# A change to a kernel

A Trainium2 kernel in raw Bass. Each change is traced through the code before it is run; then its result is given, and at the end why.

## The inputs

From the reference program:

~~~python
kernel_name = 'mk_flamingo_gated_d2_seqx_r8_6e9c35'
~~~

The reference program's inputs, by name, type and shape:

~~~text
x: float32 [8, 128, 512]
ctx_4096: float32 [8, 128, 512]
mask_BxSxS2_bk0: bool [8, 128, 128]
g_xattn: float32 [2]
g_ffn: float32 [2]
L0_ffn_A_w: float32 [512, 512]
L0_ffn_B_w: float32 [512, 512]
L0_ffn_Wq_w: float32 [16, 512]
L0_ffn_keys: float32 [64, 16]
L1_xattn_position_bias: float32 [32, 128, 128]
L1_xattn_ln_weight: float32 [512]
L1_xattn_w_q: float32 [4096, 512]
L1_xattn_w_k: float32 [4096, 512]
L1_xattn_w_v: float32 [4096, 512]
L1_xattn_w_out: float32 [512, 4096]
L1_ffn_w1: int32 [5504, 64]
L1_ffn_s1: float32 [11008]
L1_ffn_w2: int32 [5504, 64]
L1_ffn_s2: float32 [11008]
L1_ffn_w3: int32 [5504, 64]
L1_ffn_s3: float32 [11008]
~~~

## The kernel

This version passes the check below. Parts that the changes do not touch are left out, as marked.

~~~python
from contextlib import ExitStack
import concourse.bass as bass
import concourse.mybir as mybir
F32 = mybir.dt.float32
F32R = mybir.dt.float32r
I32 = mybir.dt.int32
U8 = mybir.dt.uint8
ALU = mybir.AluOpType
ACT = mybir.ActivationFunctionType
AX = mybir.AxisListType
P = 128
B = 8
D = 512
DC = D // P
T = B * P
HALF = T // 2
HB = B // 2
NE, RANK, TOPK, RD = 64, 8, 16, 16
LORA_SCALE = 32 / TOPK
HEADS, DH = 32, 128
PAIRS = HEADS // 2
# ... lines 22 to 26 left out
FAR = 1e30
LOWEST = -3.0e38
TAKEN = -1.0e38
QK0, QK1, WV, WO = range(4)
BLK = 1024
(LN1_T, SIM, CONTEXT, LN2_T, ROUTE, EXPERTS, GATED_T, MIX, LN3_T) = range(9)
ORDER = [(LN1_T, 0), (LN1_T, 1), (SIM, 0), (SIM, 1), (CONTEXT, 0), (CONTEXT, 1), (LN2_T, 0), (ROUTE, 0),
         (LN2_T, 1), (ROUTE, 1), (EXPERTS, 0), (EXPERTS, 1), (GATED_T, 0), (GATED_T, 1), (MIX, 0),
         (MIX, 1), (LN3_T, 0), (LN3_T, 1)]
def gated_layers(nc, x, ctx, ctxT, mask, small, norm_w, wq_r, keysT, ab, weights, bias, words, scales, out):
    with ExitStack() as stack:
        def sb(name, shape, dt=F32):
            return stack.enter_context(nc.sbuf_tensor(name, shape, dt))
        def sem(name):
            return stack.enter_context(nc.semaphore(name))
        psum = stack.enter_context(nc.psum_tensor("psum", [P, 8, 512], F32))
        PS = [psum[:, i, :] for i in range(8)]
        X = sb("X", [P, B, D])
# ... lines 45 to 52 stand in the diff
        ident = sb("ident", [P, P])
        par = sb("par", [P, 4])
        gate = sb("gate", [P, 4])
        wqr, kyT = XN[0:RD, 6, :], XN[0:RD, 7, 0:NE]
        stat = sb("stat", [P, B, 6])
        mv = sb("mv", [P, B, 2])
        vareps = sb("vareps", [P, B])
        mhalf = sb("mhalf", [P, B])
        rstd = sb("rstd", [P, B])
        nmr = sb("nmr", [P, B])
        rms = sb("rms", [P, B])
        negmax = sb("negmax", [P, B])
        esum = sb("esum", [P, B])
        rsum = sb("rsum", [P, B])
        top = sb("top", [P, B, 16])
        keep = sb("keep", [P, B])
# ... lines 69 to 72 left out
        def cut(t, at, *dims):
            n = 1
            for d in dims:
                n *= d
            v = t[:, at:at + n]
            if len(dims) == 2:
                v = v.rearrange("p (a b) -> p a b", a=dims[0])
            if len(dims) == 3:
                v = v.rearrange("p (a b c) -> p a b c", a=dims[0], b=dims[1])
            return v
        c_hi, c_lo = cut(R, 0, B, D), cut(R, 4096, B, D)
        zT_hi, zT_lo = cut(R, 0, DC, T), cut(R, 4096, DC, T)
# ... lines 85 to 91 stand in the diff
                return R[:, at:at + 1024]
            return part
        v_hi, v_lo = cut(R, 0, B, 256), cut(R, 2048, B, 256)
        at_hi, at_lo = cut(R, 4096, 2, T), cut(R, 6144, 2, T)
        w_hi = [R[:, 8192:9216], R[:, 12288:13312], R[:, 10240:11264], R[:, 14336:15360]]
        w_lo = [R[:, 9216:10240], R[:, 13312:14336], R[:, 11264:12288], R[:, 15360:16384]]
        q_hi, q_lo = R[:, 16384:16896], R[:, 16896:17408]
        kk = cut(R, 17408, HB, 2 * P)
# ... lines 100 to 105 left out
        V_FILLS = {0: (0, 1), 2: (6, 7)}
# ... lines 107 to 115 left out
        def half(h):
            return range(HB * h, HB * h + HB)
        def hid_bank(t, m):
            return (2 * t + m + 1) % 4
        f_hi, f_lo = R[:, 8192:8192 + CHUNK], R[:, 8192 + CHUNK:8192 + 2 * CHUNK]
        h_hi, h_lo = R[:, 0:1024], R[:, 1024:2048]
        rawT, rawC = cut(RAW1, 0, DC, T), cut(RAW2, 0, B, D)
        madd = cut(RAW2, 0, B, P)
        bm = [cut(RAW2, 1024, HB, P), cut(RAW2, 1536, HB, P)]
        S2 = cut(RAW2, 2048, HB, P)
        E = cut(RAW2, 2560, HB, P)
# ... lines 127 to 133 stand in the diff
        fd = RAW2[:, 1024:1024 + CHUNK]
        nw = RAW2[:, 3584:4096]
        ld_x = [sem("ld_x0"), sem("ld_x1")]
# ... lines 137 to 143 stand in the diff
        rms_in, rms_ready, y_ready = sem("rms_in"), sem("rms_ready"), sem("y_ready")
        filled = sem("filled")
        drained = sem("drained")
        hi0 = sem("hi0")
        max0, exp0, p_hi0 = sem("max0"), sem("exp0"), sem("p_hi0")
        gate_max, gate_exp, zg_ready = sem("gate_max"), sem("gate_exp"), sem("zg_ready")
        v0 = sem("v0")
        rsum_ready = sem("rsum_ready")
        mask_ready = sem("mask_ready")
        w_hi_s = [sem(f"w_hi{i}") for i in range(4)]
        w_ready = [sem(f"w_ready{i}") for i in range(4)]
        qk_done, qk_hi_s, qk_lo_s = sem("qk_done"), sem("qk_hi"), sem("qk_lo")
        sc_done, bm_ready, bm_free = sem("sc_done"), sem("bm_ready"), sem("bm_free")
        bm_summed = sem("bm_summed")
        max_s, nmx_s, exp_s, rs_s, p_s = (sem(n) for n in ("max_s", "nmx_s", "exp_s", "rs_s", "p_s"))
        pt_done, pt_hi_s, pt_lo_s = sem("pt_done"), sem("pt_hi"), sem("pt_lo")
        pv_done, pv_summed = sem("pv_done"), sem("pv_summed")
        at_hi_s, at_lo_s = sem("at_hi"), sem("at_lo")
        fill_done, v_hi_s, fill_free = sem("fill_done"), sem("v_hi"), sem("fill_free")
        ld_f, deq_s, f13_hi, f13_ready, f2_hi, f2_ready = (
            sem(n) for n in ("ld_f", "deq_s", "f13_hi", "f13_ready", "f2_hi", "f2_ready"))
        ab_done, silu_s, h_s, h_hi_s, h_lo_s = (
            sem(n) for n in ("ab_done", "silu_s", "h_s", "h_hi", "h_lo"))
        o_done, o_free = sem("o_done"), sem("o_free")
        stored = sem("stored")
# ... lines 169 to 174 stand in the diff
        def _(sp):
            sp.dma_start(par[:], small).then_inc(ld_small, 16)
            sp.dma_start(wqr, wq_r).then_inc(ld_small, 16)
            sp.dma_start(kyT, keysT).then_inc(ld_small, 16)
            for h in range(2):
                sp.dma_start(X[:, HB * h:HB * h + HB, :],
# ... lines 181 to 199 stand in the diff
                sp.wait_ge(mask_ready, 1)
                sp.wait_ge(bm_ready, n * 4)
                sp.dma_start(bias_t, bias[bass.ds(n, 1)]).then_inc(ld_bias, 16)
            def load_chunk(j):
                sp.dma_start(fw, words[j]).then_inc(ld_f, 16)
                sp.dma_start(fs, scales[j]).then_inc(ld_f, 16)
            for k in range(4):
                sp.wait_ge(w_ready[k], PAIRS)
            load_chunk(0)
            with sp.Fori(1, HC) as j:
                sp.wait_ge(w_ready[WO], PAIRS)
                sp.wait_ge(deq_s, j * 7)
                load_chunk(bass.ds(j, 1))
            for b in range(B):
                sp.wait_ge(o_free, 4 + B * (HC - 1) + b + 1)
                sp.dma_start(out[b], X[:, b, :]).then_inc(stored, 16)
            sp.wait_ge(stored, 16 * B)
        @block.gpsimd
        def _(pool):
            pool.memset(ident[:], 0.0).then_inc(ident_ready, 1)
            pool.memset(mhalf[:], -0.5).then_inc(ident_ready, 1)
# ... lines 221 to 228 stand in the diff
                for h in range(2):
                    o = slice(HB * h, HB * h + HB)
# ... lines 231 to 241 stand in the diff
                                   ALU.subtract).then_inc(w_ready[k], 1)
            weight_lo(WV, 0)
            weight_lo(QK0, 0)
            for h in range(2):
                o = slice(HB * h, HB * h + HB)
                pool.wait_ge(stats_ready, 5 + h)
                pool.tensor_tensor(rstd[:, o], vareps[:, o], mhalf[:, o], ALU.pow).then_inc(rstd_ready, 1)
# ... lines 249 to 254 stand in the diff
                for u in range(4):
                    h, t = unit(u)
                    pool.wait_ge(bm_free, i * 4 + (u + 1))
                    pool.tensor_tensor(bm[u % 2], madd[:, HB * t:HB * t + HB, :],
                                       bias_t[:, h:h + 1, :].broadcast_to([P, HB, P]),
                                       ALU.add).then_inc(bm_ready, 1)
# ... lines 261 to 281 left out
        def _(act):
            def copy(o, i, **k):
                return act.activation(o, i, ACT.Copy, **k)
            act.wait_ge(ld_small, 48)
            act.activation(gate[:], par[:], ACT.Tanh).then_inc(gates_ready, 1)
            def normalise(n, h):
                act.wait_ge(nmr_ready, 2 * n - 1 + h)
                for b in range(HB * h, HB * h + HB):
                    act.activation(XN[:, b, :], X[:, b, :], ACT.Identity, bias=nmr[:, b:b + 1],
# ... lines 291 to 320 stand in the diff
            for h in range(2):
                normalise(2, h)
                for b in range(HB * h, HB * h + HB):
                    hi_T(grp(LN2_T, b), b, xT_hi)
            for b in range(B):
                act.wait_ge(gate_max, b + 1)
                act.activation(eg[:, b, :], sc0[:, b, :], ACT.Exp, bias=negmax[:, b:b + 1]).then_inc(gate_exp, 1)
            for b in range(B):
                hi_T(grp(GATED_T, b), b, zT_hi)
            def weight_hi(k, n):
                act.wait_ge(ld_w[k], n * 16 + 16)
# ... lines 332 to 340 stand in the diff
                copy(pT_hi, PS[2].rearrange("p (a b) -> p a b", a=HB)).then_inc(pt_hi_s, 1)
            def attended(i, u):
                h, t = unit((u - 1) % 4)
                act.wait_ge(pv_summed, i * 4 + u)
                copy(at_hi[:, h, HALF * t:HALF * t + HALF].rearrange("p (a b) -> p a b", a=HB), E
                     ).then_inc(at_hi_s, 1)
            def pair(i, first=False, last=False):
                def value(k):
                    act.wait_ge(fill_done, fills(i, k, first))
# ... lines 350 to 355 stand in the diff
                    if u > 0 or not first:
                        pT(i, u)
                    if u == 0:
                        weight_hi(QK1, i)
                    elif u == 2:
                        weight_hi(WO, i)
                    elif u == 3 and not last:
                        weight_hi(QK0, i + 1)
                    act.wait_ge(qk_done, i * 8 + (2 * u + 2))
# ... lines 365 to 371 stand in the diff
                        exped = act.activation(E[:, b, :], S2[:, b, :], ACT.Exp, bias=u_nmx[:, b:b + 1],
                                               accum_out=u_sum[:, b:b + 1])
                    exped.then_inc(exp_s, 1)
                    if u == 3 and not last:
# ... lines 376 to 381 stand in the diff
            pair(PAIRS - 1, last=True)
            pT(PAIRS, 0)
            attended(PAIRS, 0)
            def split_13(n):
                act.wait_ge(deq_s, n * 7 + 7)
                copy(f_hi[:, 0:2 * DC * P], fd[:, 0:2 * DC * P]).then_inc(f13_hi, 1)
            def split_2(n):
                copy(f_hi[:, 2 * DC * P:CHUNK], fd[:, 2 * DC * P:CHUNK]).then_inc(f2_hi, 1)
# ... lines 390 to 397 left out
            def chunk(j, more):
                for t in range(2):
                    act.wait_ge(ab_done, j * 4 + (2 * t + 1))
                    act.activation(hbuf[t], PS[hid_bank(t, 0)], ACT.Silu).then_inc(silu_s, 1)
                    act.wait_ge(h_s, j * 2 + (t + 1))
                    copy(h_hi[:, HALF * t:HALF * t + HALF], hbuf[t]).then_inc(h_hi_s, 1)
# ... lines 404 to 412 left out
        def _(dve):
            own = [0]
            def step(ins):
                own[0] += 1
                return ins.then_inc(v0, 1)
            def settle():
                dve.wait_ge(v0, own[0])
            def sub(o, a, b):
                return dve.tensor_tensor(o, a, b.bitcast(F32), ALU.subtract)
            his = [0]
# ... lines 423 to 429 stand in the diff
                for b in half(h):
                    step(dve.bn_stats(stat[:, b, :], X[:, b, :]))
                settle()
                for b in half(h):
                    step(dve.bn_aggr(mv[:, b, :], stat[:, b, :]))
                settle()
                dve.tensor_scalar(vareps[:, o], mv[:, o, 1], EPS, None, ALU.add).then_inc(stats_ready, 1)
            def norm_shift(n, h):
                o = slice(HB * h, HB * h + HB)
                dve.wait_ge(rstd_ready, 2 * n - 1 + h)
                dve.scalar_tensor_tensor(nmr[:, o], mv[:, o, 0], -1.0, rstd[:, o], ALU.mult, ALU.mult
                                         ).then_inc(nmr_ready, 1)
            for h in range(2):
                dve.wait_ge(ld_x[h], 16)
                norm_stats(h)
                norm_shift(1, h)
            dve.wait_ge(hi0, 1)
            his[0] = 1
# ... lines 448 to 458 stand in the diff
            for h in range(2):
# ... lines 460 to 469 stand in the diff
            def add_in(g, b, k):
                dve.wait_ge(filled, g + 1)
                dve.scalar_tensor_tensor(X[:, b, :], PS[g % 8], gate[:, k:k + 1], X[:, b, :],
                                         ALU.mult, ALU.add).then_inc(drained, 1)
            def add_half_and_norm(stage, h, k, n):
                for b in half(h):
                    add_in(grp(stage, b), b, k)
                    if h == 1 and b == HB + 1:
                        norm_shift(n, 0)
                dve.wait_ge(drained, grp(stage, HB * h + HB - 1) + 1)
                norm_stats(h)
# ... lines 481 to 493 stand in the diff
                for b in half(h):
                    step(dve.max(top[:, b, 0:8], sc0[:, b, :]))
                settle()
                for b in half(h):
                    dve.tensor_scalar(negmax[:, b:b + 1], top[:, b, 0:1], -1.0, None, ALU.mult).then_inc(gate_max, 1)
                for b in half(h):
                    step(dve.match_replace(sc1[:, b, :], top[:, b, 0:8], sc0[:, b, :], LOWEST))
                settle()
                for b in half(h):
# ... lines 503 to 518 left out
                for b in half(h):
                    dve.wait_ge(filled, grp(EXPERTS, b) + 1)
                    dve.tensor_tensor(XN[:, b, :].rearrange("p (e r) -> p e r", e=NE),
                                      PS[grp(EXPERTS, b) % 8].rearrange("p (e r) -> p e r", e=NE),
                                      eg[:, b, :].rearrange("p (e o) -> p e o", o=1).broadcast_to([P, NE, RANK]),
                                      ALU.mult).then_inc(drained, 1)
            for b in range(B):
                lo_T(grp(GATED_T, b), b, zT_hi, zT_lo)
            def rms_input(h):
                o = slice(HB * h, HB * h + HB)
                settle()
                step(dve.tensor_tensor(vareps[:, o], mv[:, o, 1], rstd[:, o], ALU.mult))
                settle()
# ... lines 532 to 568 stand in the diff
                w2 = fw[:, 2 * DC * P:CHUNK].rearrange("p (m r) -> p r m", r=4)
                for k in range(5):
                    part = fw[:, W13] if k == 0 else w2[:, k - 1, :]
# ... lines 572 to 575 left out
                dve.tensor_tensor(fd[:, W13], fw[:, W13], fs[:, W13], ALU.mult).then_inc(deq_s, 1)
                dve.tensor_tensor(fd[:, 2 * DC * P:CHUNK], fw[:, 2 * DC * P:CHUNK], fs[:, 2 * DC * P:CHUNK],
                                  ALU.mult).then_inc(deq_s, 1)
            def pT(i, u):
                dve.wait_ge(pt_hi_s, i * 4 + u)
                sub(pT_lo, PS[2].rearrange("p (a b) -> p a b", a=HB), pT_hi).then_inc(pt_lo_s, 1)
            def attended(i, u):
# ... lines 583 to 585 left out
                dve.tensor_reduce(E, sc.rearrange("p b (s q) -> p b q s", s=2), AX.X, ALU.add).then_inc(pv_summed, 1)
# ... lines 587 to 589 left out
            def add_out(i, k, first=False):
                n = k + 2 if k < 6 else k - 8
                dve.wait_ge(fill_done, fills(i, k, first))
                dve.scalar_tensor_tensor(X[:, n, :], PS[fill_bank(i, k, first)], gate[:, 1:2], X[:, n, :],
                                         ALU.mult, ALU.add).then_inc(fill_free, 1)
            def pair(i, first=False, last=False):
                def value(k):
                    n = k if k < 2 else k - 4
                    dve.wait_ge(v_hi_s, i * 4 + (n + 1))
                    sub(v_lo[:, 2 * n:2 * n + 2, :], PS[fill_bank(i, k, first)].rearrange("p (a b) -> p a b", a=2),
                        v_hi[:, 2 * n:2 * n + 2, :]).then_inc(fill_free, 1)
                def maxima(u):
                    dve.wait_ge(sc_done, i * 4 + (u + 1))
                    dve.wait_ge(bm_ready, i * 4 + (u + 1))
                    dve.tensor_tensor(bm[u % 2], sc[:, :, P:2 * P], bm[u % 2], ALU.add).then_inc(bm_summed, 1)
                    dve.wait_ge(mask_ready, 1)
# ... lines 606 to 611 left out
                    dve.tensor_scalar(u_nmx[:], u_max[:], -1.0, None, ALU.mult).then_inc(nmx_s, 1)
                    dve.sem_inc(bm_free, 1)
                def normed(u):
                    t = unit(u)[1]
                    dve.wait_ge(exp_s, i * 4 + (u + 1))
                    dve.reciprocal(u_rs[:], u_sum[:]).then_inc(rs_s, 1)
                    dve.wait_ge(rs_s, i * 8 + (2 * u + 1))
                    dve.tensor_tensor(u_rs[:], u_rs[:], keep[:, HB * t:HB * t + HB], ALU.mult).then_inc(rs_s, 1)
# ... lines 620 to 632 stand in the diff
                    for k in outs[0:1]:
                        add_out(i, k, first)
# ... lines 635 to 647 stand in the diff
            pair(PAIRS - 1, last=True)
            pT(PAIRS, 0)
            dve.wait_ge(fill_free, 3 + 12 * PAIRS - 4)
            norm_stats(0)
            attended(PAIRS, 0)
            norm_shift(4, 0)
# ... lines 654 to 663 left out
            def hidden(j, t):
                dve.wait_ge(silu_s, j * 2 + (t + 1))
                dve.wait_ge(ab_done, j * 4 + (2 * t + 2))
                dve.tensor_tensor(hbuf[t], PS[hid_bank(t, 1)], hbuf[t], ALU.mult).then_inc(h_s, 1)
            def hidden_lo(j, t):
                dve.wait_ge(h_hi_s, j * 2 + (t + 1))
                at = slice(HALF * t, HALF * t + HALF)
                sub(h_lo[:, at], hbuf[t], h_hi[:, at]).then_inc(h_lo_s, 1)
            def chunk(j, more):
# ... lines 673 to 680 left out
                for n in range(B):
                    dve.wait_ge(o_done, j * 8 + (n + 1))
                    dve.scalar_tensor_tensor(X[:, n, :], PS[4 + n % 4], gate[:, 3:4], X[:, n, :],
                                             ALU.mult, ALU.add).then_inc(o_free, 1)
# ... lines 685 to 688 left out
        def _(pe):
            def split_mm(o, wh, wl, mh, ml, first, last):
                pe.matmul(o, wh, mh, start=first, stop=False)
                pe.matmul(o, wh, ml, start=False, stop=False)
                return pe.matmul(o, wl, mh, start=False, stop=last)
# ... lines 694 to 704 stand in the diff
                last = pe.matmul(PS[0][:, c * NE:(c + 1) * NE], wqr[:, c * P:(c + 1) * P], kyT,
                                 start=True, stop=True)
            last.then_inc(filled, 1)
            pe.wait_ge(ident_ready, 3)
            def product(g, ps, b, src_hi, src_lo, m_hi, m_lo):
                t = slice(b * P, (b + 1) * P)
# ... lines 711 to 756 stand in the diff
                for b in range(HB):
                    last = pe.transpose(PS[2][:, b * P:(b + 1) * P], E[:, b, :], ident[:])
                last.then_inc(pt_done, 1)
            def attend(i, u, first=False):
                h, t = unit((u - 1) % 4)
                v = slice(h * DH, (h + 1) * DH)
                pe.wait_ge(pt_lo_s, i * 4 + u)
                if h == 0:
                    pe.wait_ge(fill_free, 3 + fills(i, V_FILLS[2 * t][1], first))
                for b in range(HB):
                    n = HB * t + b
                    pe.matmul(sc[:, b, :], v_hi[:, n, v], pp[:, b, :], start=True, stop=False)
                    last = pe.matmul(sc[:, b, :], v_lo[:, n, v], pp[:, b, :], start=False, stop=True)
                last.then_inc(pv_done, 1)
            def output_tile(i, k, h, first=False):
# ... lines 772 to 776 left out
                last = split_mm(PS[fill_bank(i, k, first)], at_hi[:, h, t], at_lo[:, h, t], w_hi[WO][:, w],
                                w_lo[WO][:, w], h == 0, h == 1)
                if h == 1:
                    last.then_inc(fill_done, 1)
            def pair(i, first=False):
                def project(u, s):
                    h, half_ = unit(u)
                    hi, lo = (xT_hi, xT_lo) if s == 0 else (cT_hi, cT_lo)
                    t = slice(HALF * half_, HALF * half_ + HALF)
                    for c in range(DC):
                        w = slice((s * DC + c) * P, (s * DC + c + 1) * P)
                        last = split_mm(PS[s], w_hi[h][:, w], w_lo[h][:, w], hi[:, c, t], lo[:, c, t],
                                        c == 0, c == DC - 1)
                    last.then_inc(qk_done, 1)
                def value(k, part):
                    a, cs = part // 2, range(DC // 2 * (part % 2), DC // 2 * (part % 2 + 1))
                    n = 2 * (k if k < 2 else k - 4) + a
                    if part == 0:
                        pe.wait_ge(fill_free, fills(i, k, first))
                    t = slice(n * P, (n + 1) * P)
                    for c in cs:
                        w = slice(c * 256, (c + 1) * 256)
                        last = split_mm(PS[fill_bank(i, k, first)][:, a * 256:(a + 1) * 256], cT_hi[:, c, t],
                                        cT_lo[:, c, t], w_hi[WV][:, w], w_lo[WV][:, w], c == 0, c == DC - 1)
                    if part == 3:
                        last.then_inc(fill_done, 1)
                def scores(u):
# ... lines 804 to 806 left out
                    for b in range(HB):
                        t = slice(b * P, (b + 1) * P)
                        pe.matmul(sc[:, b, :], q_hi[:, t], kk[:, b, :], start=True, stop=False)
                        last = pe.matmul(sc[:, b, :], q_lo[:, t], kk[:, b, :], start=False, stop=True)
                    last.then_inc(sc_done, 1)
                def row_fills(u, eighth):
                    if u in V_FILLS:
# ... lines 814 to 823 stand in the diff
                    if u > 0 or not first:
                        attend(i, u, first)
                    if u == 0:
                        pe.wait_ge(w_ready[WV], i + 1)
                    if u == 1 and not first:
                        pe.wait_ge(at_lo_s, i * 4)
# ... lines 830 to 840 stand in the diff
            transpose_p(PAIRS, 0)
            attend(PAIRS, 0)
# ... lines 843 to 847 left out
            for b in half(0):
                pe.wait_ge(xn_ready, 3 * B + b + 1)
                transpose_tile(LN4 + b, b)
            pe.wait_ge(drained, LN4 + HB)
            pe.sem_inc(o_free, 4)
            def hidden(j, t):
                at = slice(HALF * t, HALF * t + HALF)
                for m in range(2):
                    for c in range(DC):
                        w = slice((m * DC + c) * P, (m * DC + c + 1) * P)
                        last = split_mm(PS[hid_bank(t, m)], f_hi[:, w], f_lo[:, w], xT_hi[:, c, at],
                                        xT_lo[:, c, at], c == 0, c == DC - 1)
                    last.then_inc(ab_done, 1)
# ... lines 861 to 872 left out
            for b in half(1):
                pe.wait_ge(xn_ready, 3 * B + b + 1)
                transpose_tile(LN4 + b, b)
            pe.wait_ge(drained, LN4 + B)
# ... lines 877 to 883 left out
def _layouts(np, a):
# ... lines 885 to 899 left out
    bias = a["L1_xattn_position_bias"].reshape(PAIRS, 2, P, P).transpose(0, 2, 1, 3)
# ... lines 901 to 940 left out
~~~

## The check

Each version is built for the chip and then run in the instruction-level simulator with its race detector on. The run must end, and the outputs must be finite and agree with the reference within bounds. A version can fail by a data race, a semaphore race, a deadlock, NaN or inf, wrong values, a read of memory that it has not written, or a refusal by the build. The simulator fills memory that was never written with NaN and refuses most reads of bytes that still belong to an earlier tile.

## Change 1, to the kernel above

~~~diff
--- before.py
+++ after.py
@@ -45,8 +45,8 @@
         XN = sb("XN", [P, B, D])
         xT_hi = sb("xT_hi", [P, DC, T], F32R)
         xT_lo = sb("xT_lo", [P, DC, T], F32R)
-        cT_hi = sb("cT_hi", [P, DC, T], F32R)
-        cT_lo = sb("cT_lo", [P, DC, T], F32R)
+        cT = sb("cT", [P, 2, DC, T], F32R)
+        cT_hi, cT_lo = cT[:, 0], cT[:, 1]
         RAW1 = sb("RAW1", [P, 4096])
         RAW2 = sb("RAW2", [P, 4096])
         R = sb("R", [P, 19456], F32R)
@@ -85,7 +85,8 @@
         a_hi, a_lo = cut(R, 8192, DC, D), cut(R, 10240, DC, D)
         b_hi, b_lo = cut(R, 12288, DC, D), cut(R, 14336, DC, D)
         p_hi, p_lo = cut(R, 16384, B, P), cut(R, 17408, B, P)
-        g_hi, g_lo = cut(R, 18432, DC, NE), cut(R, 18688, DC, NE)
+        g = cut(R, 18432, 2, DC, NE)
+        g_hi, g_lo = g[:, 0], g[:, 1]
         def ab_part(half):
             def part(c):
                 at = (8192, 12288)[c // 2] + 2048 * half + 1024 * (c % 2)
@@ -127,7 +128,8 @@
         bias_t = cut(RAW2, 3072, 2, P)
         mask8 = RAW2[:, 3328:3584].bitcast(U8).rearrange("p (b k) -> p b k", b=B)
         sc0, sc1, eg = cut(RAW2, 2048, B, NE), cut(RAW2, 2560, B, NE), cut(RAW2, 1024, B, NE)
-        e0 = XN
+        e0, s0 = XN[:, :, 0:P], XN[:, :, P:2 * P]
+        y0 = cut(RAW2, 1024, HB, D)
         hbuf = [RAW2[:, 2560:3072], RAW2[:, 0:512]]
         fw = RAW1[:, 0:CHUNK + SHIFTS].bitcast(I32)
         fs = RAW1[:, 2048:2048 + CHUNK]
@@ -137,7 +139,9 @@
         ld_small, ld_ctxT, ld_ctx, ld_ab, ld_mask, ld_bias = (
             sem(n) for n in ("ld_small", "ld_ctxT", "ld_ctx", "ld_ab", "ld_mask", "ld_bias"))
         ld_w = [sem(f"ld_w{i}") for i in range(4)]
-        ident_ready, const_hi, const_lo = sem("ident_ready"), sem("const_hi"), sem("const_lo")
+        ident_ready = sem("ident_ready")
+        const_hi, const_hi_v, const_lo_v, const_lo = (
+            sem(n) for n in ("const_hi", "const_hi_v", "const_lo_v", "const_lo"))
         gates_ready = sem("gates_ready")
         stats_ready, rstd_ready, nmr_ready, xn_ready = (
             sem(n) for n in ("stats_ready", "rstd_ready", "nmr_ready", "xn_ready"))
@@ -169,6 +173,8 @@
         def grp(stage, b):
             return 1 + HB * ORDER.index((stage, b // HB)) + b % HB
         LAST0 = grp(LN3_T, B - 1)
+        def bank(g):
+            return (7, 2)[(g - grp(LN3_T, HB)) % 2] if grp(LN3_T, HB) <= g <= LAST0 else g % 8
         LN4 = LAST0 + 1
         block = stack.enter_context(nc.Block())
         @block.sync
@@ -181,19 +187,20 @@
                              x[HB * h:HB * h + HB].rearrange("b p d -> p b d")).then_inc(ld_x[h], 16)
             sp.dma_start(rawT, ctxT.rearrange("(c p) t -> p c t", p=P)).then_inc(ld_ctxT, 16)
             sp.dma_start(rawC, ctx.rearrange("b p d -> p b d")).then_inc(ld_ctx, 16)
-            sp.wait_ge(const_lo, DC)
+            sp.wait_ge(const_lo_v, DC)
             sp.dma_start(RAW1[:, :], ab).then_inc(ld_ab, 16)
-            sp.wait_ge(const_lo, 2 * DC)
+            sp.wait_ge(const_lo_v, DC + 2)
+            sp.wait_ge(const_lo, 2)
             sp.dma_start(mask8, mask.rearrange("b q k -> q b k")).then_inc(ld_mask, 16)
             sp.dma_start(nw, norm_w).then_inc(ld_mask, 16)
             sp.dma_start(bias_t, bias[0]).then_inc(ld_bias, 16)
-            sp.wait_ge(const_lo, 3 * DC)
+            sp.wait_ge(const_lo, 2 + DC)
             for k in (WV, QK0, QK1, WO):
                 sp.dma_start(RAW1[:, k * BLK:(k + 1) * BLK],
                              weights[0, :, k * BLK:(k + 1) * BLK]).then_inc(ld_w[k], 16)
             with sp.Fori(1, PAIRS) as n:
                 for k in (WV, QK0, QK1, WO):
-                    sp.wait_ge(const_lo, 3 * DC)
+                    sp.wait_ge(const_lo, 2 + DC)
                     sp.wait_ge(w_ready[k], n)
                     sp.dma_start(RAW1[:, k * BLK:(k + 1) * BLK],
                                  weights[bass.ds(n, 1), :, k * BLK:(k + 1) * BLK]).then_inc(ld_w[k], 16)
@@ -221,8 +228,8 @@
             pool.wait_ge(ident_ready, 2)
             pool.affine_select(out=ident[:], in_=ident[:], compare_op=ALU.not_equal, fill=1.0, base=0,
                                pattern=[[-1, P]], channel_multiplier=1).then_inc(ident_ready, 1)
-            def const_lows(first, hi, lo, raw):
-                for c in range(DC):
+            def const_lows(first, chunks, hi, lo, raw):
+                for c in chunks:
                     pool.wait_ge(const_hi, first + c + 1)
                     pool.tensor_tensor(lo(c), raw(c), hi(c).bitcast(F32), ALU.subtract).then_inc(const_lo, 1)
             def inverse_root(n):
@@ -231,11 +238,10 @@
                     pool.wait_ge(stats_ready, 2 * n - 1 + h)
                     pool.tensor_tensor(rstd[:, o], vareps[:, o], mhalf[:, o], ALU.pow).then_inc(rstd_ready, 1)
             inverse_root(1)
-            const_lows(0, lambda c: cT_hi[:, c, :], lambda c: cT_lo[:, c, :], lambda c: rawT[:, c, :])
-            const_lows(DC, lambda c: c_hi[:, 2 * c:2 * c + 2, :], lambda c: c_lo[:, 2 * c:2 * c + 2, :],
+            const_lows(2, (2, 3), lambda c: c_hi[:, 2 * c:2 * c + 2, :], lambda c: c_lo[:, 2 * c:2 * c + 2, :],
                        lambda c: rawC[:, 2 * c:2 * c + 2, :])
-            const_lows(2 * DC, ab_part(0), ab_part(1), lambda c: RAW1[:, c * 1024:(c + 1) * 1024])
             inverse_root(2)
+            const_lows(2 + DC, range(DC), ab_part(0), ab_part(1), lambda c: RAW1[:, c * 1024:(c + 1) * 1024])
             def weight_lo(k, n):
                 pool.wait_ge(w_hi_s[k], n + 1)
                 pool.tensor_tensor(w_lo[k], RAW1[:, k * BLK:(k + 1) * BLK], w_hi[k].bitcast(F32),
@@ -249,6 +255,7 @@
                 pool.wait_ge(rms_in, 1 + h)
                 pool.tensor_tensor(rms[:, o], vareps[:, o], mhalf[:, o], ALU.pow).then_inc(rms_ready, 1)
             pool.wait_ge(mask_ready, 1)
+            pool.wait_ge(filled, grp(LN3_T, HB - 1) + 1)
             pool.sem_inc(bm_free, 2)
             def pair(i, more):
                 pool.wait_ge(ld_bias, i * 16 + 16)
@@ -291,30 +298,35 @@
                                    scale=rstd[:, b:b + 1]).then_inc(xn_ready, 1)
             def hi_T(g, b, dst):
                 act.wait_ge(filled, g + 1)
-                copy(dst[:, :, b * P:(b + 1) * P], PS[g % 8].rearrange("p (c t) -> p c t", c=DC)
+                copy(dst[:, :, b * P:(b + 1) * P], PS[bank(g)].rearrange("p (c t) -> p c t", c=DC)
                      ).then_inc(hi0, 1)
             act.wait_ge(filled, 1)
             normalise(1, 0)
             copy(g_hi, PS[0][:, 0:DC * NE].rearrange("p (c e) -> p c e", c=DC)).then_inc(hi0, 1)
             for b in range(HB):
                 hi_T(grp(LN1_T, b), b, xT_hi)
-            act.wait_ge(ld_ctxT, 16)
-            for c in range(DC):
-                copy(cT_hi[:, c, :], rawT[:, c, :]).then_inc(const_hi, 1)
             normalise(1, 1)
             for b in range(HB, B):
                 hi_T(grp(LN1_T, b), b, xT_hi)
-            act.wait_ge(ld_ctx, 16)
-            for c in range(DC):
-                copy(c_hi[:, 2 * c:2 * c + 2, :], rawC[:, 2 * c:2 * c + 2, :]).then_inc(const_hi, 1)
+            act.wait_ge(ld_ctxT, 16)
+            for c in range(2):
+                copy(cT_hi[:, c, :], rawT[:, c, :]).then_inc(const_hi, 1)
+            def ctx_hi(cs):
+                act.wait_ge(ld_ctx, 16)
+                for c in cs:
+                    copy(c_hi[:, 2 * c:2 * c + 2, :], rawC[:, 2 * c:2 * c + 2, :]).then_inc(const_hi, 1)
             for h in range(2):
-                for b in range(HB * h, HB * h + HB):
+                for b in half(h):
                     act.wait_ge(max0, b + 1)
-                    act.activation(e0[:, b, 0:P], PS[grp(SIM, b) % 8][:, 0:P], ACT.Exp, bias=negmax[:, b:b + 1],
+                    act.activation(e0[:, b, :], s0[:, b, :], ACT.Exp, bias=negmax[:, b:b + 1],
                                    scale=float(P) ** -0.5, accum_out=esum[:, b:b + 1]).then_inc(exp0, 1)
-                for b in range(HB * h, HB * h + HB):
+                if h == 0:
+                    ctx_hi((0, 1))
+                for b in half(h):
                     act.wait_ge(rsum_ready, b + 1)
-                    copy(p_hi[:, b, :], e0[:, b, 0:P], scale=rsum[:, b:b + 1]).then_inc(p_hi0, 1)
+                    copy(p_hi[:, b, :], e0[:, b, :], scale=rsum[:, b:b + 1]).then_inc(p_hi0, 1)
+                if h == 0:
+                    ctx_hi((2, 3))
             act.wait_ge(ld_ab, 16)
             for c in range(DC):
                 copy(ab_part(0)(c), RAW1[:, c * 1024:(c + 1) * 1024]).then_inc(const_hi, 1)
@@ -332,9 +344,8 @@
                 copy(w_hi[k], RAW1[:, k * BLK:(k + 1) * BLK]).then_inc(w_hi_s[k], 1)
             weight_hi(WV, 0)
             weight_hi(QK0, 0)
-            for h in range(2):
-                normalise(3, h)
-            for b in range(B):
+            normalise(3, 0)
+            for b in half(0):
                 hi_T(grp(LN3_T, b), b, xT_hi)
             def pT(i, u):
                 act.wait_ge(pt_done, i * 4 + u)
@@ -350,6 +361,9 @@
                     n = k if k < 2 else k - 4
                     copy(v_hi[:, 2 * n:2 * n + 2, :], PS[fill_bank(i, k, first)].rearrange("p (a b) -> p a b", a=2)
                          ).then_inc(v_hi_s, 1)
+                if first:
+                    value(V_FILLS[0][0])
+                    normalise(3, 1)
                 for u in range(4):
                     act.wait_ge(qk_done, i * 8 + (2 * u + 1))
                     copy(q_hi, PS[0]).then_inc(qk_hi_s, 1)
@@ -365,7 +379,7 @@
                     copy(k_hi, PS[1].rearrange("p (a b) -> p a b", a=HB)).then_inc(qk_hi_s, 1)
                     if u > 0 or not first:
                         attended(i, u)
-                    if u in V_FILLS:
+                    if u in V_FILLS and not (first and u == 0):
                         value(V_FILLS[u][0])
                     act.wait_ge(nmx_s, i * 4 + (u + 1))
                     for b in range(HB):
@@ -376,6 +390,9 @@
                         weight_hi(WV, i + 1)
                     if u in V_FILLS:
                         value(V_FILLS[u][1])
+                    if first and u == 0:
+                        for b in half(1):
+                            hi_T(grp(LN3_T, b), b, xT_hi)
             pair(0, first=True)
             with act.Fori(1, PAIRS - 1) as i:
                 pair(i)
@@ -423,7 +440,7 @@
             def lo_T(g, b, hi, lo):
                 his[0] += 1
                 dve.wait_ge(hi0, his[0])
-                sub(lo[:, :, b * P:(b + 1) * P], PS[g % 8].rearrange("p (c t) -> p c t", c=DC),
+                sub(lo[:, :, b * P:(b + 1) * P], PS[bank(g)].rearrange("p (c t) -> p c t", c=DC),
                     hi[:, :, b * P:(b + 1) * P]).then_inc(drained, 1)
             def norm_stats(h):
                 o = slice(HB * h, HB * h + HB)
@@ -448,11 +465,24 @@
             sub(g_lo, PS[0][:, 0:DC * NE].rearrange("p (c e) -> p c e", c=DC), g_hi).then_inc(drained, 1)
             for b in range(B):
                 lo_T(grp(LN1_T, b), b, xT_hi, xT_lo)
+                if b == HB - 1:
+                    dve.wait_ge(ld_ctxT, 16)
+                    for c in (2, 3):
+                        dve.tensor_copy(cT_hi[:, c, :], rawT[:, c, :]).then_inc(const_hi_v, 1)
+                    for c in (2, 3):
+                        dve.wait_ge(const_hi_v, c - 1)
+                        sub(cT_lo[:, c, :], rawT[:, c, :], cT_hi[:, c, :]).then_inc(const_lo_v, 1)
+            for c in range(2):
+                dve.wait_ge(const_hi, c + 1)
+                sub(cT_lo[:, c, :], rawT[:, c, :], cT_hi[:, c, :]).then_inc(const_lo_v, 1)
             scale0 = float(P) ** -0.5
             for h in range(2):
                 for b in half(h):
                     dve.wait_ge(filled, grp(SIM, b) + 1)
-                    step(dve.tensor_reduce(esum[:, b:b + 1], PS[grp(SIM, b) % 8][:, 0:P], AX.X, ALU.max))
+                    step(dve.tensor_reduce(s0[:, b, :], PS[grp(SIM, b) % 8][:, 0:2 * P].rearrange(
+                        "p (s k) -> p k s", s=2), AX.X, ALU.add))
+                    settle()
+                    step(dve.tensor_reduce(esum[:, b:b + 1], s0[:, b, :], AX.X, ALU.max))
                     settle()
                     dve.tensor_scalar(negmax[:, b:b + 1], esum[:, b:b + 1], -scale0, None, ALU.mult
                                       ).then_inc(max0, 1)
@@ -460,10 +490,15 @@
                 for b in half(h):
                     dve.wait_ge(exp0, b + 1)
                     dve.reciprocal(rsum[:, b:b + 1], esum[:, b:b + 1]).then_inc(rsum_ready, 1)
+                if h == 0:
+                    for c in range(2):
+                        dve.wait_ge(const_hi, 2 + c + 1)
+                        sub(c_lo[:, 2 * c:2 * c + 2, :], rawC[:, 2 * c:2 * c + 2, :],
+                            c_hi[:, 2 * c:2 * c + 2, :]).then_inc(const_lo_v, 1)
                 for b in half(h):
                     dve.wait_ge(rsum_ready, b + 1)
                     dve.wait_ge(p_hi0, b + 1)
-                    dve.scalar_tensor_tensor(p_lo[:, b, :], e0[:, b, 0:P], rsum[:, b:b + 1],
+                    dve.scalar_tensor_tensor(p_lo[:, b, :], e0[:, b, :], rsum[:, b:b + 1],
                                              p_hi[:, b, :].bitcast(F32), ALU.mult, ALU.subtract
                                              ).then_inc(drained, 1)
             dve.wait_ge(gates_ready, 1)
@@ -481,13 +516,14 @@
             for h in range(2):
                 add_half_and_norm(CONTEXT, h, 0, 2)
             norm_shift(2, 1)
-            dve.wait_ge(const_lo, 2 * DC)
+            dve.wait_ge(const_lo, 2)
             for h in range(2):
                 for b in half(h):
                     lo_T(grp(LN2_T, b), b, xT_hi, xT_lo)
                 for b in half(h):
                     dve.wait_ge(filled, grp(ROUTE, b) + 1)
-                    dve.tensor_copy(sc0[:, b, :], PS[grp(ROUTE, b) % 8][:, 0:NE]).then_inc(drained, 1)
+                    dve.tensor_reduce(sc0[:, b, :], PS[grp(ROUTE, b) % 8][:, 0:2 * NE].rearrange(
+                        "p (s e) -> p e s", s=2), AX.X, ALU.add).then_inc(drained, 1)
             for h in range(2):
                 o = slice(HB * h, HB * h + HB)
                 dve.wait_ge(drained, grp(ROUTE, HB * h + HB - 1) + 1)
@@ -532,37 +568,37 @@
                 step(dve.tensor_tensor(vareps[:, o], vareps[:, o], rstd[:, o], ALU.mult))
                 settle()
                 dve.tensor_scalar(vareps[:, o], vareps[:, o], EPS, None, ALU.add).then_inc(rms_in, 1)
-            def attention_input(h):
-                for b in half(h):
-                    dve.wait_ge(xn_ready, 2 * B + b + 1)
-                    step(dve.scalar_tensor_tensor(X[:, b, :], XN[:, b, :], gate[:, 1:2], X[:, b, :],
-                                                  ALU.mult, ALU.add))
-                settle()
-                dve.wait_ge(rms_ready, 1 + h)
-                for b in half(h):
-                    dve.scalar_tensor_tensor(XN[:, b, :], XN[:, b, :], rms[:, b:b + 1], nw, ALU.mult, ALU.mult
-                                             ).then_inc(y_ready, 1)
+            def attention_residual(b):
+                step(dve.scalar_tensor_tensor(X[:, b, :], XN[:, b, :], gate[:, 1:2], X[:, b, :],
+                                              ALU.mult, ALU.add))
+            def attention_input(b):
+                dve.scalar_tensor_tensor(y0[:, b, :] if b < HB else XN[:, b, :], XN[:, b, :], rms[:, b:b + 1], nw,
+                                         ALU.mult, ALU.mult).then_inc(y_ready, 1)
+            dve.wait_ge(ld_mask, 32)
+            dve.tensor_scalar(madd, mask8, -1.0, FAR, ALU.add, ALU.mult).then_inc(mask_ready, 1)
+            step(dve.tensor_reduce(keep[:], mask8, AX.X, ALU.max))
             for b in half(0):
                 add_in(grp(MIX, b), b, 2)
             dve.wait_ge(drained, grp(MIX, HB - 1) + 1)
             norm_stats(0)
-            dve.wait_ge(ld_mask, 32)
-            for b in half(1):
-                add_in(grp(MIX, b), b, 2)
-                if b == HB:
-                    norm_shift(3, 0)
-                    rms_input(0)
+            add_in(grp(MIX, 4), 4, 2)
+            norm_shift(3, 0)
+            rms_input(0)
+            add_in(grp(MIX, 5), 5, 2)
+            dve.wait_ge(xn_ready, 2 * B + HB)
+            dve.wait_ge(rms_ready, 1)
             attention_input(0)
+            attention_input(1)
+            add_in(grp(MIX, 6), 6, 2)
+            attention_input(2)
+            attention_input(3)
+            add_in(grp(MIX, 7), 7, 2)
             dve.wait_ge(drained, grp(MIX, B - 1) + 1)
             norm_stats(1)
+            for b in half(0):
+                lo_T(grp(LN3_T, b), b, xT_hi, xT_lo)
             norm_shift(3, 1)
             rms_input(1)
-            attention_input(1)
-            dve.tensor_scalar(madd, mask8, -1.0, FAR, ALU.add, ALU.mult).then_inc(mask_ready, 1)
-            step(dve.tensor_reduce(keep[:], mask8, AX.X, ALU.max))
-            for b in range(B):
-                lo_T(grp(LN3_T, b), b, xT_hi, xT_lo)
-            settle()
             def dequantise(n):
                 dve.wait_ge(ld_f, n * 32 + 32)
                 W13 = slice(0, 2 * DC * P)
@@ -620,13 +656,26 @@
                     dve.wait_ge(rs_s, i * 8 + (2 * u + 2))
                     dve.tensor_tensor(E, E, u_rs[:].rearrange("p (a o) -> p a o", o=1).broadcast_to([P, HB, P]),
                                       ALU.mult).then_inc(p_s, 1)
+                if first:
+                    value(V_FILLS[0][0])
+                    dve.wait_ge(xn_ready, 3 * B)
+                    for b in half(1):
+                        attention_residual(b)
+                    dve.wait_ge(rms_ready, 2)
+                    settle()
                 for u in range(4):
                     dve.wait_ge(qk_hi_s, i * 8 + (2 * u + 1))
                     sub(q_lo, PS[0], q_hi).then_inc(qk_lo_s, 1)
+                    if first and u == 0:
+                        attention_input(4)
+                        attention_input(5)
                     if u > 0 or not first:
                         pT(i, u)
                     dve.wait_ge(qk_hi_s, i * 8 + (2 * u + 2))
                     sub(k_lo, PS[1].rearrange("p (a b) -> p a b", a=HB), k_hi).then_inc(qk_lo_s, 1)
+                    if first and u == 0:
+                        attention_input(6)
+                        attention_input(7)
                     if u > 0 or not first:
                         attended(i, u)
                     outs = [] if first and u == 1 else list(O_FILLS.get(u, []))
@@ -635,13 +684,19 @@
                     maxima(u)
                     for k in outs[1:2]:
                         add_out(i, k, first)
-                    if u in V_FILLS:
+                    if u in V_FILLS and not (first and u == 0):
                         value(V_FILLS[u][0])
                     normed(u)
                     for k in outs[2:4]:
                         add_out(i, k, first)
                     if u in V_FILLS:
                         value(V_FILLS[u][1])
+                    if first and u == 0:
+                        for b in half(1):
+                            lo_T(grp(LN3_T, b), b, xT_hi, xT_lo)
+                        for b in half(0):
+                            attention_residual(b)
+                        settle()
             pair(0, first=True)
             with dve.Fori(1, PAIRS - 1) as i:
                 pair(i)
@@ -694,11 +749,13 @@
             def claim(g):
                 if g >= 8:
                     pe.wait_ge(drained, g - 7)
-                return PS[g % 8]
-            def transpose_tile(g, b):
+                if grp(LN3_T, HB + 2) <= g <= LAST0:
+                    pe.wait_ge(drained, g - 1)
+                return PS[bank(g)]
+            def transpose_tile(g, b, src=XN):
                 ps = claim(g)
                 for c in range(DC):
-                    last = pe.transpose(ps[:, c * P:(c + 1) * P], XN[:, b, c * P:(c + 1) * P], ident[:])
+                    last = pe.transpose(ps[:, c * P:(c + 1) * P], src[:, b, c * P:(c + 1) * P], ident[:])
                 last.then_inc(filled, 1)
             pe.wait_ge(ld_small, 48)
             for c in range(DC):
@@ -711,46 +768,52 @@
                 for c in range(DC):
                     last = split_mm(ps, src_hi[:, c, t], src_lo[:, c, t], m_hi(c), m_lo(c), c == 0, c == DC - 1)
                 last.then_inc(filled, 1)
+            def both_halves(g, ps, b, m):
+                t = slice(b * P, (b + 1) * P)
+                for c in range(DC):
+                    pe.matmul(ps, xT_hi[:, c, t], m(c), start=c == 0, stop=False)
+                    last = pe.matmul(ps, xT_lo[:, c, t], m(c), start=False, stop=c == DC - 1)
+                last.then_inc(filled, 1)
             for stage, h in ORDER:
                 if (stage, h) == (SIM, 0):
-                    pe.wait_ge(const_lo, DC)
+                    pe.wait_ge(const_lo_v, DC)
                 if (stage, h) == (CONTEXT, 0):
-                    pe.wait_ge(const_lo, 2 * DC)
+                    pe.wait_ge(const_lo_v, DC + 2)
+                if (stage, h) == (CONTEXT, 1):
+                    pe.wait_ge(const_lo, 2)
                 if (stage, h) == (EXPERTS, 0):
-                    pe.wait_ge(const_lo, 3 * DC)
+                    pe.wait_ge(const_lo, 2 + DC)
                 for b in range(HB * h, HB * h + HB):
-                    g = grp(stage, b)
+                    f = grp(stage, b)
                     t = slice(b * P, (b + 1) * P)
                     if stage == LN1_T:
                         pe.wait_ge(xn_ready, b + 1)
-                        transpose_tile(g, b)
+                        transpose_tile(f, b)
                     elif stage == SIM:
                         pe.wait_ge(drained, grp(LN1_T, b) + 1)
-                        product(g, claim(g)[:, 0:P], b, xT_hi, xT_lo, lambda c: cT_hi[:, c, t],
-                                lambda c: cT_lo[:, c, t])
+                        both_halves(f, claim(f)[:, 0:2 * P], b, lambda c: cT[:, :, c, t])
                     elif stage == CONTEXT:
                         pe.wait_ge(drained, grp(SIM, b) + 1)
-                        split_mm(claim(g), p_hi[:, b, :], p_lo[:, b, :], c_hi[:, b, :], c_lo[:, b, :],
+                        split_mm(claim(f), p_hi[:, b, :], p_lo[:, b, :], c_hi[:, b, :], c_lo[:, b, :],
                                  True, True).then_inc(filled, 1)
                     elif stage == LN2_T:
                         pe.wait_ge(xn_ready, B + b + 1)
-                        transpose_tile(g, b)
+                        transpose_tile(f, b)
                     elif stage == ROUTE:
                         pe.wait_ge(drained, grp(LN2_T, b) + 1)
-                        product(g, claim(g)[:, 0:NE], b, xT_hi, xT_lo, lambda c: g_hi[:, c, :],
-                                lambda c: g_lo[:, c, :])
+                        both_halves(f, claim(f)[:, 0:2 * NE], b, lambda c: g[:, :, c, :])
                     elif stage == EXPERTS:
-                        product(g, claim(g), b, xT_hi, xT_lo, lambda c: a_hi[:, c, :], lambda c: a_lo[:, c, :])
+                        product(f, claim(f), b, xT_hi, xT_lo, lambda c: a_hi[:, c, :], lambda c: a_lo[:, c, :])
                     elif stage == GATED_T:
                         pe.wait_ge(drained, grp(EXPERTS, b) + 1)
-                        transpose_tile(g, b)
+                        transpose_tile(f, b)
                     elif stage == MIX:
                         pe.wait_ge(drained, grp(GATED_T, b) + 1)
-                        product(g, claim(g), b, zT_hi, zT_lo, lambda c: b_hi[:, c, :], lambda c: b_lo[:, c, :])
-                    else:
+                        product(f, claim(f), b, zT_hi, zT_lo, lambda c: b_hi[:, c, :], lambda c: b_lo[:, c, :])
+                    elif h == 0:
                         pe.wait_ge(y_ready, b + 1)
-                        transpose_tile(g, b)
-            pe.wait_ge(drained, LAST0 + 1)
+                        transpose_tile(f, b, y0)
+            pe.wait_ge(drained, grp(LN3_T, HB - 1) + 1)
             pe.sem_inc(fill_free, 3)
             def transpose_p(i, u):
                 pe.wait_ge(p_s, i * 4 + u)
@@ -814,10 +877,16 @@
                         value(V_FILLS[u][eighth // 4], eighth % 4)
                     elif u == 3 or not first:
                         output_tile(i, O_FILLS[u][eighth // 2], eighth % 2, first)
+                if first:
+                    pe.wait_ge(w_ready[WV], i + 1)
+                    for eighth in range(4):
+                        row_fills(0, eighth)
                 for u in range(4):
                     if u < 2:
                         pe.wait_ge(w_ready[u], i + 1)
                     project(u, 0)
+                    if first and u == 1:
+                        pe.wait_ge(drained, LAST0 + 1)
                     if u > 0 or not first:
                         transpose_p(i, u)
                     project(u, 1)
@@ -830,11 +899,16 @@
                     if u == 3:
                         pe.wait_ge(w_ready[WO], i + 1)
                         pe.wait_ge(at_lo_s, i * 4 + 2)
-                    for eighth in range(3):
+                    ahead = 4 if first and u == 0 else 0
+                    for eighth in range(ahead, max(ahead, 3)):
                         row_fills(u, eighth)
                     scores(u)
-                    for eighth in range(3, 8):
+                    for eighth in range(max(ahead, 3), 8):
                         row_fills(u, eighth)
+                    if first and u == 0:
+                        for b in half(1):
+                            pe.wait_ge(y_ready, b + 1)
+                            transpose_tile(grp(LN3_T, b), b)
             pair(0, first=True)
             with pe.Fori(1, PAIRS) as i:
                 pair(i)
~~~

### Trace

1. Hunks in order.
 - `cT` merges cT_hi and cT_lo. `g` merges g_hi and g_lo.
 - `e0` and `s0` are column ranges of XN. `y0` is RAW2[1024:3072].
 - const_hi_v and const_lo_v are new semaphores.
 - `bank(g)` puts LN3_T half 1 in PSUM banks 7 and 2.
 - SP thresholds change. Pool const_lows is cut to context chunks 2 and 3, then ab, and Pool gains a `filled` wait.
 - ACT moves its context copies, exps from `s0`, and moves normalise(3,1) and half of hi_T into pair 0.
 - DVE does the cT lows, some c lows and the two-part reductions. The mask work moves earlier. Residual, input and lo_T are split.
 - PE gains `both_halves`, a second wait in `claim`, transposes from y0, V fill 0 first, and LN3_T half 1 after u=0.

2. Layout. `cut(R, 18432, 2, DC, NE)` takes 512 columns. `g[:, 0]` is 18432..18688 and `g[:, 1]` starts at 18688, as before. cT occupies the same total bytes as the two old tensors. PE renames its stage-loop variable to `f`, so `lambda c: g[:, :, c, :]` reaches the outer tensor. `claim(g)` only has a parameter of that name.

3. Do the const counts agree? ACT increments const_hi for cT 0,1 (1,2), c chunks 0..3 (3..6) and ab (7..10). DVE waits 1,2 for cT and `2 + c + 1` = 3,4 for c. Pool waits `first + c + 1` = 5,6 with first=2, then 7..10 with first=6. These match the chunks. const_hi_v is waited at `c - 1` = 1,2 for c=2,3. const_lo_v reaches 2, 4, then 6 = DC+2. const_lo reaches 2, then 6 = 2+DC. Each semaphore has one incrementing engine.

4. Is RAW1 or RAW2 overwritten too early? The ab DMA waits const_lo_v >= 4, after both DVE reads and, through const_hi, ACT's reads of rawT. The mask DMA waits const_lo_v 6 and const_lo 2, so all rawC lows are done. DVE writes sc0/sc1 over rawC chunk 2 only after `dve.wait_ge(const_lo, 2)`. Closed.

5. SIM. PE waits const_lo_v 4 and drained for LN1_T. `both_halves` streams 2x128 moving columns against xT_hi and xT_lo into 256 fp32 columns, within one bank. It starts only on the first matmul and stops on the last. The sum over s gives all four products, which includes the old three. The moving operand steps in free dimensions only, so it meets the SBUF page's partition rule. The 2-D output against a 3-D moving operand has equal counts (256; 128 for ROUTE).

6. Does s0 collide with XN readers? DVE writes s0 after filled for SIM b. PE's matmuls complete in program order (the Trainium skill's TensorE page), so all LN1_T transposes are over. A `settle()` separates the s0 reduction from the max, and another precedes negmax. That matters because the VectorE page warns that same-engine read-after-write is unsafe. ACT waits max0 before reading s0. XN slots 6,7 as wqr/kyT were read before group 0's `filled`.

7. Is there a cycle in SIM/CONTEXT? ACT runs four exps, ctx_hi(0,1), p_hi 0..3, then ctx_hi(2,3). DVE runs eight maxima, four reciprocals, c lows 0,1 (const_hi 3,4), then p_lo. CONTEXT half 0 uses c rows 0..3, covered by const_lo_v 6. Half 1 adds const_lo 2. Pool does these before `inverse_root(2)`, and they need only ACT copies, so there is no cycle. ab lows after inverse_root(2) feed only EXPERTS and the weight loads.

8. Mask work. madd covers RAW2[0:1024], free since rawC ended. `ld_mask` 32 precedes it. keep's `step` is covered by later settles, the first in norm_stats(0), well before `normed`.

9. y0. DVE writes rows 0..3 after xn_ready 20 and rms_ready 1. Rows 0,1 share bytes with bm[0] and bm[1], and rows 2,3 with S2 and E. Pool now waits `filled, grp(LN3_T, HB - 1) + 1` = 69 before giving bm_free 2, so the bm writes follow all y0 transposes. S2 is written behind sc_done and E behind nmx_s, both downstream of PE's later work. eg shares y0 rows 0,1: its DVE readers came with EXPERTS, and MIX depends on their drained counts. The gate_exp wait itself lies in omitted lines.

10. Residuals. Half 0 now adds XN to X at the end of u=0. Since y went to y0, XN 0..3 still holds the normed values. Half 1 updates X before attention_input(4..7) overwrites XN, with xn_ready 24 and a settle between. ACT's reads of X are finished by xn_ready. add_out in pair 0 is suppressed at u=1 and starts later, after the half-0 `settle()`.

11. Banks. LN3_T groups are 65..72. Half 0 uses banks 1..4. Half 1 gives 69→7, 70→2, 71→7, 72→2. PE waited drained 69 earlier, so 63 (bank 7) and 66 (bank 2) are free. 71 waits drained 70 (group 69 drained) and 72 waits 71 (group 70 drained). hi_T and lo_T both read `PS[bank(g)]`. Bank 2 is next taken by transpose_p at u=1, after `pe.wait_ge(drained, LAST0 + 1)` = 73. Does bank 7 hold V fill 1 when 69 is written? fill_bank is in omitted lines. Three initial fill_free credits suggest three fill banks, and the printed lines do not place fill 1 in bank 7. This stays open.

12. Pair 0, u=0, for a cycle.
 - PE: V fill 0, project q, project k, scores, fill 1 (`ahead` 4, so eighths 4..7), four transposes waiting y_ready 5..8.
 - ACT: value 0, normalise(3,1), q_hi, k_hi, exps, value 1, hi_T half 1.
 - DVE: lo_T half 0, norm_shift(3,1), rms_input(1), value 0, residual half 1, q_lo, inputs 4,5, k_lo, inputs 6,7, maxima, normed, value 1, lo_T half 1.
 
 normalise(3,1) needs nmr_ready 6, given before DVE waits v_hi_s 1. Pool's rms for h=1 needs rms_in 2, also given earlier. value 0 needs w_ready[WV] 1, made by Pool before its stats waits. Every wait points backwards.

13. Are the fills still in order? PE, ACT and DVE all take fill 0, then fill 1, and skip the old value 0, ACT and DVE with `not (first and u == 0)` and PE with `ahead`.

14. xT half 1. Is it read before it is written? The waits `u < 2: w_ready[u]` and `V_FILLS[2 * t]` fit unit(u) = (u%2, u//2), so u=0,1 project half 0 only. project(2) comes after drained 73. ACT's and DVE's xT half-1 writes overlap only half-0 reads. hi0 order on ACT matches `his` on DVE. xn_ready ends at 24, so the LN4 waits at 25 and up stand.

15. Weighing: no counter, lifetime or order is found broken. The riskiest new access is the reuse of banks 7 and 2 inside pair 0, closed for bank 2 and for half 1 by drained 73 and for 71/72 by `pe.wait_ge(drained, g - 1)`. The unseen fill_bank is the residual risk, with the 3-D moving operand behind it. The y0 overlap is closed by Pool's `filled` wait. The forecast is a pass.

Verdict before the run: it passes the check (chance of passing: 84 in 100).

### Result

The version passed the check.

## Why change 1 passed

A near version failed with a data race:

~~~text
PsumBankConflict: PSUM bank conflict (core 0): Activation READ(psum) and the earlier PE WRITE(psum) both use PSUM bank 2, partitions 0-31, and nothing orders them: the earlier instruction is PE instruction #572 and engine Activation is only synchronized with PE instructions through #556.
Prior Instruction I-2567 :  PE Matmult out=[dt.float32@psum_set+1408:[[4096, 128], [1, 128]]] in=[dt.float32@ident_set:[[128, 128], [1, 128]], dt.float32@RAW2_set+2944:[[4096, 128], [1, 128]]] start_tensor_calc=True stop_tensor_calc=True is_transpose=True tile_size=(128, 128) tile_position=(0, 0)  update:S[pt_done]++1
[cut]
~~~

From that version to this one:

~~~diff
--- before.py
+++ after.py
@@ -886,4 +886,6 @@
                         pe.wait_ge(w_ready[u], i + 1)
                     project(u, 0)
+                    if first and u == 1:
+                        pe.wait_ge(drained, LAST0 + 1)
                     if u > 0 or not first:
                         transpose_p(i, u)
@@ -908,6 +910,4 @@
                             pe.wait_ge(y_ready, b + 1)
                             transpose_tile(grp(LN3_T, b), b)
-                    if first and u == 1:
-                        pe.wait_ge(drained, LAST0 + 1)
             pair(0, first=True)
             with pe.Fori(1, PAIRS) as i:
~~~

The easiest place to break is PSUM bank 2 in pair 0. `bank(g)` puts groups 70 and 72 of `LN3_T` there, and `transpose_p(i, u)` at u=1 writes `PS[2]` next. Its own `pe.wait_ge(p_s, i * 4 + u)` needs only p_s 1. DVE gives that in `normed(0)`, before its `lo_T` of half 1, and nothing in it waits for ACT's `hi_T` reads.

The line that orders them is `pe.wait_ge(drained, LAST0 + 1)` ahead of `transpose_p`. LAST0 is 72, so the wait is for 73. That count needs the last `lo_T`, which itself waits on `hi0` from the last `hi_T`, so both engines have left bank 2.

The near version had the same wait only at the end of the u=1 trip, after `transpose_p`. Its message shows a PE transpose at psum+1408 (bank 2, column 384) from RAW2+2944 (E, row 3) with `pt_done`, which is `transpose_p`. It is unordered with an ACT read of bank 2. That read is likely the `hi_T` of group 70 or 72, because the message does not print it.

The rule is the message's: two engines on one bank and partitions must be ordered. The Trainium skill's PSUM page says the same per bank and quadrant, and that the chip raises `PSUM_COLLISION`. The near version on a chip: not run.

The trace in hindsight. Step 11 decided it. It placed 70 and 72 in bank 2 and named the wait for drained 73 ahead of the u=1 `transpose_p`; step 15 ranked that reuse as the riskiest access.

Step 9 is false in "eg shares y0 rows 0,1". `eg` is 8 x 64 = 512 columns from 1024, so it ends at 1536 and shares row 0 only. The conclusion survives.

Step 11 guessed at the fill banks from three credits, and step 14 inferred `unit`. Step 9 left the `gate_exp` wait to omitted lines, and it stated the order of the S2 write although that line is omitted too. Step 7 is false in "feed only EXPERTS and the weight loads": `ab_part(1)` also fills `b_lo`, which MIX reads. The wait for 2 + DC ahead of EXPERTS covers MIX, so the conclusion survives. The pass shows that the simulator met no conflict on bank 7 and no race on those bytes. The exact fill map remains unprinted.

To carry over. When work that uses a PSUM bank is moved into a loop that reuses that bank, check that the wait covering every reader's last read stands before the first new write there, not merely somewhere in the same trip.
